# A change to a kernel

A Trainium2 kernel in raw Bass. Each change is traced through the code before it is run; then its result is given, and at the end why.

## The inputs

From the reference program:

~~~python
kernel_name = 'mk_seq_postln_d2_jaxref_r4_1926a8'
~~~

The reference program's inputs, by name, type and shape:

~~~text
L0_attn_x: float32 [4, 1024, 256]
L0_attn_conv_weight: float32 [256, 1, 4]
L0_attn_conv_bias: float32 [256]
L0_attn_Wr_w: float32 [256, 256]
L0_attn_Wr_b: float32 [256]
L0_attn_Wi_w: float32 [256, 256]
L0_attn_Wi_b: float32 [256]
L0_attn_log_a: float32 [256]
L0_attn_out_w: float32 [256, 256]
L0_attn_norm_w: float32 [256]
L0_ffn_W1: float32 [256, 1024]
L0_ffn_b1: float32 [1024]
L0_ffn_W2: float32 [1024, 256]
L0_ffn_b2: float32 [256]
L1_attn_in_proj_w: float32 [512, 256]
L1_attn_conv_w: float32 [256, 1, 4]
L1_attn_conv_b: float32 [256]
L1_attn_x_proj_w: float32 [33, 256]
L1_attn_dt_proj_w: float32 [256, 1]
L1_attn_dt_proj_b: float32 [256]
L1_attn_A_log: float32 [256, 16]
L1_attn_out_proj_w: float32 [256, 256]
L1_ffn_w1: float32 [256, 1024]
L1_ffn_b1: float32 [1024]
L1_ffn_w2: float32 [1024, 256]
L1_ffn_b2: float32 [256]
~~~

## The kernel

This version passes the check below. Parts that the changes do not touch are left out, as marked.

~~~python
from contextlib import ExitStack
from dataclasses import dataclass
from itertools import accumulate
import concourse.bass as bass
from concourse import mybir
from concourse.alu_op_type import AluOpType as ALU
ACT = mybir.ActivationFunctionType
F32 = mybir.dt.float32
F32R = mybir.dt.float32r
P = 128
D = 256
H = D // P
L = 1024
NSEQ = 4
T = 512
# ... lines 16 to 20 left out
FF = 1024
FB = FF // P
# ... lines 23 to 34 left out
CONV_W, CONV_B, WR_B, WI_B, LOG_A = 0, 4, 5, 6, 7
MCONV_W, MCONV_B, DT_W, DT_B, A_LOG = 8, 12, 13, 14, 15
# ... lines 37 to 43 stand in the diff
    i: int
    seq: int
# ... lines 46 to 69 left out
CHUNKS = cut()
NCHUNK = len(CHUNKS)
BLOCKS = [0, *accumulate(ch.nb for ch in CHUNKS)]
PAIRS = [0, *accumulate(ch.nj for ch in CHUNKS)]
SAVED = [0, *accumulate(0 if ch.closes else NS for ch in CHUNKS)]
def build(nc, xT, x, par, ffb, rows, gateT, outT, inT, xpT, opT, w1a, w2a, w1b, w2b, out):
    ctx = ExitStack()
    with ctx:
        def sb(name, shape, dt=F32):
            return ctx.enter_context(nc.sbuf_tensor(name, shape, dt))
        def bank(name):
            return ctx.enter_context(nc.psum_tensor(name, [P, T], F32))
        def sem(name):
            return ctx.enter_context(nc.semaphore(name))
# ... lines 84 to 90 left out
        half_bias = sb("half_bias", [P, H, 2])
# ... lines 92 to 96 left out
        gate_w = sb("gate_w", [P, H, 2 * D])
# ... lines 98 to 105 left out
        conv = sb("conv", [P, H, T])
        tg = sb("tg", [P, 2 * H, T])
# ... lines 108 to 135 left out
        x3T = tg[:, 0:H, :]
        st6 = sb("st6", [P, TB, 6])
        mv = sb("mv", [P, TB, 2])
        row_st6 = sb("row_st6", [P, FB, 6])
        row_mv = sb("row_mv", [P, FB, 2])
# ... lines 141 to 145 left out
        pA = [bank("pA0"), bank("pA1")]
        pC = [bank("pC0"), bank("pC1")]
        pS = ctx.enter_context(nc.psum_tensor("pS", [P, 2, H, T], F32))
        def inputs(n):
            return pS[:, n % 2, :, :]
        def C_bank(n):
# ... lines 152 to 157 stand in the diff
            ln_om sq_ready d_ready g_ready b_ready h_scan out_mm sq_sum ms_ready rms_ready o_scaled o_weighed
            x1T_mm x1T_ready x1b_ready up0_mm relu0 down0_mm
            x2T_mm x2T_ready x_mm z_mm hist_ready xi_ready mconv_first mtap_ready mconv_sum tz_ready zz_ready tcv_ready v_ready
# ... lines 161 to 163 left out
        S = {n: sem(n) for n in names}
        weight_loaded = {n: sem(f"{n}_loaded") for n in "gate xp out w1_0 w2_0 in op w1_1 w2_1".split()}
        xt_loaded = [sem(f"xt_loaded{n}") for n in range(2)]
        sum_ready, ms_row, ve_ready, rstd_ready, norm_ready = (
            [sem(f"{k}{n}") for n in range(4)] for k in ("sum_ready", "ms_row", "ve", "rstd_ready", "norm"))
        LN_GATE, LN_PREP, LN_Y, LN_OUT = range(4)
# ... lines 170 to 183 left out
        def conv_done(eng, ch):
            if ch.i < EARLY:
                eng.wait_ge(S["conv_early"], H * PAD * (ch.i + 1))
            else:
                eng.wait_ge(S["conv_sum"], PAD * (ch.i + 1 - EARLY))
        @block.sync
        def _(sp):
# ... lines 191 to 193 left out
            def load(ch):
                if ch.i >= 2:
                    if ch.i - 2 < EARLY:
                        sp.wait_ge(S["conv_early"], H * PAD * (ch.i - 1))
                    else:
                        sp.wait_ge(S["tap_ready"], H * PAD * (ch.i - 1 - EARLY))
                sp.dma_start(xt[ch.side][:, :, 0:PAD + ch.T], xT[:, :, ch.seq, ch.t0:ch.t0 + PAD + ch.T]).then_inc(xt_loaded[ch.side], 16)
            def load_rows(ch):
                if ch.i > 0:
                    sp.wait_ge(sum_ready[LN_GATE], ch.i)
                g = ch.t0 // P
                sp.dma_start(xtok[:, 0:ch.nb, :], x_blocks[:, ch.seq, g:g + ch.nb, :]).then_inc(S["xtok_loaded"], 16)
            def store(ch):
                sp.wait_ge(norm_ready[LN_OUT], BLOCKS[ch.i + 1])
                g = ch.t0 // P
                sp.dma_start(out_blocks[:, ch.seq, g:g + ch.nb, :], x3b[:, 0:ch.nb, :]).then_inc(S["stored"], 16)
            def load_weights():
                def weight(n, dst, src):
                    sp.dma_start(dst, src.rearrange("(h k) n -> k h n", k=P)).then_inc(weight_loaded[n], 16)
                weight("gate", gate_w[:], gateT)
                sp.dma_start(ffb_sb[:], ffb[:]).then_inc(S["small_loaded"], 16)
                sp.dma_start(rows_sb[:], rows.rearrange("(o a) d -> o a d", o=1).to_broadcast([P, 3, D])).then_inc(S["small_loaded"], 16)
# ... lines 216 to 237 left out
        def _(pool):
# ... lines 239 to 249 left out
            def gate_scales(ch):
                c, nb, n = ch.i, ch.nb, LN_GATE
                pool.wait_ge(S["meanvar"], BLOCKS[c + 1])
                nc.gpsimd.tensor_tensor(ve[n][:, 0:nb], mv[:, 0:nb, 1], eps_rows[:, 0, 0:nb], ALU.add).then_inc(ve_ready[n], 1)
                nc.gpsimd.tensor_scalar(neg_mean[:, 0:nb], mv[:, 0:nb, 0], -1.0, None, ALU.mult).then_inc(S["neg_ready"], 1)
                pool.wait_ge(ve_ready[n], c + 1)
                nc.gpsimd.tensor_tensor(rstd[n][:, 0:nb], ve[n][:, 0:nb], minus_half[:, 0:nb], ALU.pow).then_inc(rstd_ready[n], 1)
                pool.wait_ge(S["neg_ready"], c + 1)
                pool.wait_ge(rstd_ready[n], c + 1)
                nc.gpsimd.tensor_tensor(shift[:, 0:nb], neg_mean[:, 0:nb], rstd[n][:, 0:nb], ALU.mult).then_inc(S["shift_ready"], 1)
            def row_scales(n, ch):
                c, nb = ch.i, ch.nb
                pool.wait_ge(ms_row[n], BLOCKS[c + 1])
# ... lines 263 to 265 left out
            def add_bias(n, layer, src, dst, done, ch):
                if ch.i == 0:
                    pool.wait_ge(S["b2_centred"], 2)
                pool.wait_ge(norm_ready[n], BLOCKS[ch.i + 1])
# ... lines 270 to 273 left out
            def conv_add(ch, k):
# ... lines 275 to 277 left out
                if k == 1:
                    pool.wait_ge(S["conv_first"], H * (ch.i + 1))
# ... lines 280 to 282 left out
                nc.gpsimd.tensor_tensor(conv[:, :, 0:ch.T], conv[:, :, 0:ch.T], tap[:, :, 0:ch.T], ALU.add).then_inc(S["conv_sum"], 1)
# ... lines 284 to 291 left out
            def inv_rms(ch):
                c, nb = ch.i, ch.nb
                pool.wait_ge(S["sq_sum"], BLOCKS[c + 1])
                nc.gpsimd.tensor_tensor(ms[:, 0:nb], ssq[:, 0:nb], eps_rows[:, 1, 0:nb], ALU.add).then_inc(S["ms_ready"], 1)
                pool.wait_ge(S["ms_ready"], c + 1)
                nc.gpsimd.tensor_tensor(rms[:, 0:nb], ms[:, 0:nb], minus_half[:, 0:nb], ALU.pow).then_inc(S["rms_ready"], 1)
            def rms_residual(ch):
                c = ch.i
                pool.wait_ge(S["o_scaled"], BLOCKS[c + 1])
# ... lines 301 to 306 left out
                nc.gpsimd.tensor_tensor(x1[:, 0:ch.nb, :], x1[:, 0:ch.nb, :], xtok[:, 0:ch.nb, :], ALU.add).then_inc(sum_ready[LN_GATE], 1)
# ... lines 308 to 316 left out
            def decay_steps(ch):
                c = ch.i
                pool.wait_ge(S["la_scan"], 2 * c + 2)
                nc.gpsimd.tensor_tensor(decay[:, :, 0:ch.T], st[:, 0:H, 1:1 + ch.T], st[:, 0:H, 0:ch.T], ALU.subtract).then_inc(S["dl_ready"], 1)
            def readout(ch, gate):
                if gate is not None:
                    conv_done(pool, gate)
# ... lines 324 to 330 left out
            def opening(ahead, gate, prep, scan, tail):
                if gate is not None:
                    decay_steps(gate)
# ... lines 334 to 365 stand in the diff
                save_carry(scan, 5)
                mconv_add(prep, 2)
                sum_states(scan, 6)
# ... lines 369 to 383 stand in the diff
                save_carry(scan, 12)
                sum_states(scan, 10)
                sum_states(scan, 11)
# ... lines 387 to 397 stand in the diff
                save_carry(scan, 1)
                readout(tail, gate)
                row_scales(LN_PREP, prep)
                sum_states(scan, 1)
# ... lines 402 to 408 stand in the diff
                save_carry(scan, 4)
# ... lines 410 to 417 left out
                inv_rms(gate)
                rms_residual(gate)
                save_carry(scan, 8)
                gate_scales(gate)
# ... lines 422 to 600 left out
        def _(act):
# ... lines 602 to 604 left out
            nc.scalar.mul(half_bias[:], par_sb[:, :, WR_B:WI_B + 1], 0.5).then_inc(S["hb_ready"], 1)
# ... lines 606 to 609 left out
            nc.scalar.activation(ls[:, 2, :], ls[:, 1, :], ACT.Ln, bias=1.0).then_inc(S["la_ln"], 1)
            act.wait_ge(S["hb_ready"], 1)
            def conv_first(ch):
                c = ch.i
                act.wait_ge(xt_loaded[ch.side], 16 * (c // 2 + 1))
                if ch.i > 0:
                    act.wait_ge(S["sq_sum"], BLOCKS[c])
                for h in range(H):
                    nc.scalar.activation(conv[:, h, 0:ch.T], xt[ch.side][:, h, 0:ch.T], ACT.Identity, bias=par_col(h, CONV_B),
                                         scale=par_col(h, CONV_W)).then_inc(S["conv_first"], 1)
            def conv_tap(ch, k, prep):
                if ch.i < EARLY:
                    return
                if k > 1:
                    act.wait_ge(S["conv_sum"], PAD * (ch.i - EARLY) + k - 1)
                elif prep is not None:
# ... lines 626 to 629 left out
            def gate_tanh(ch, w, h):
                c = ch.i
                j = H * w + h
# ... lines 633 to 639 stand in the diff
                    act.wait_ge(S["s_ready"], 2)
                act.wait_ge(S["gate_tanh"], 4 * ch.i + 2)
                for h in range(H):
                    nc.scalar.activation(decay[:, h, 0:ch.T], tg[:, h, 0:ch.T], ACT.Identity, bias=s4[:, h:h + 1],
                                         scale=s4[:, h:h + 1]).then_inc(S["lraw"], 1)
            def a_squared(ch):
                c = ch.i
                if ch.i == 0:
                    act.wait_ge(S["s_ready"], 2)
                act.wait_ge(S["gate_tanh"], 4 * c + 2)
                for h in range(H):
                    nc.scalar.activation(inj[:, h, 0:ch.T], tg[:, h, 0:ch.T], ACT.Exp, bias=s8[:, h:h + 1],
                                         scale=s8[:, h:h + 1]).then_inc(S["a2_ready"], 1)
            def decays(ch):
                act.wait_ge(S["dl_ready"], ch.i + 1)
                nc.scalar.activation(decay[:, :, 0:ch.T], decay[:, :, 0:ch.T], ACT.Exp).then_inc(S["d_ready"], 1)
            def root_ln(ch):
                act.wait_ge(S["om_clipped"], ch.i + 1)
                nc.scalar.activation(inj[:, :, 0:ch.T], inj[:, :, 0:ch.T], ACT.Ln, scale=-1.0).then_inc(S["ln_om"], 1)
            def root_exp(ch):
                act.wait_ge(S["ln_om"], ch.i + 1)
                nc.scalar.activation(inj[:, :, 0:ch.T], inj[:, :, 0:ch.T], ACT.Exp, scale=0.5).then_inc(S["sq_ready"], 1)
            def squares(ch):
                for b in range(ch.nb):
                    act.wait_ge(S["out_mm"], PAIRS[ch.i] + b // 2 + 1)
                    nc.scalar.activation(sq[:, b, :], pC[b // 2][:, b % 2 * D:b % 2 * D + D], ACT.Square, scale=D ** -0.5,
                                         accum_out=ssq[:, b:b + 1]).then_inc(S["sq_sum"], 1)
            def over_rms(ch):
                act.wait_ge(S["rms_ready"], ch.i + 1)
                for b in range(ch.nb):
                    nc.scalar.activation(x1[:, b, :], pC[b // 2][:, b % 2 * D:b % 2 * D + D], ACT.Copy,
                                         scale=rms[:, b:b + 1]).then_inc(S["o_scaled"], 1)
# ... lines 672 to 677 left out
            def row_squares(n, ch, rows, unused):
                if n == LN_Y and ch.i > 0:
                    act.wait_ge(S["stored"], 16 * ch.i)
                for b in range(ch.nb):
                    act.wait_ge(sum_ready[n], PAIRS[ch.i] + b // 2 + 1)
# ... lines 683 to 697 left out
            def relu(layer, ch, f, before=None):
                mm, done = ((S["up0_mm"], S["relu0"]), (S["up1_mm"], S["relu1"]))[layer]
                if f == 0 and before is not None:
                    act.wait_ge((S["down1_mm"], S["down0_mm"])[layer], PAIRS[before.i + 1])
                if ch.i == 0 and layer == 0 and f == 0:
                    act.wait_ge(S["small_loaded"], 32)
                act.wait_ge(mm, FB * ch.i + f + 1)
                nc.scalar.activation(hT[:, f, 0:ch.T], pA[f % 2][:, 0:ch.T], ACT.Relu,
                                     bias=ffb_sb[:, layer, f:f + 1]).then_inc(done, 1)
            def mconv_input(ch, h):
# ... lines 708 to 711 left out
                nc.scalar.copy(xi[:, h, PAD:PAD + ch.T], pA[h][:, 0:ch.T]).then_inc(S["xi_ready"], 1)
            def mconv_first(ch, tail):
                if tail is not None:
                    act.wait_ge(S["op_mm"], PAIRS[tail.i + 1])
# ... lines 716 to 719 left out
            def mconv_tap(ch, k):
                c = ch.i
                if k > 1:
                    act.wait_ge(S["mconv_sum"], PAD * (ch.i - MEARLY) + k - 1)
# ... lines 724 to 728 left out
            def z_tanh(ch, h):
                act.wait_ge(S["z_mm"], H * ch.i + h + 1)
                nc.scalar.activation(zz[ch.side][:, h, 0:ch.T], pC[h][:, 0:ch.T], ACT.Tanh, scale=0.5).then_inc(S["tz_ready"], 1)
            def mconv_tanh(ch):
                if ch.i < MEARLY:
                    act.wait_ge(S["mconv_early"], H * PAD * (ch.i + 1))
                else:
                    act.wait_ge(S["mconv_sum"], PAD * (ch.i + 1 - MEARLY))
                nc.scalar.activation(v[:, :, 0:ch.T], cv[:, :, 0:ch.T], ACT.Tanh, scale=0.5).then_inc(S["tcv_ready"], 1)
            def x_proj_high(ch):
                act.wait_ge(S["xp_mm"], ch.i + 1)
                nc.scalar.mul(stack[ch.side][0:NXK, 0:ch.T], pA[0][0:NXK, 0:ch.T], 0.5).then_inc(S["stack_hi"], 1)
# ... lines 741 to 761 left out
            def opening(ahead, gate, prep, scan, tail):
                if gate is not None:
                    gate_tanh(gate, 0, 0)
                    gate_tanh(gate, 0, 1)
                    log_decay(gate)
                    gate_tanh(gate, 1, 0)
                    a_squared(gate)
                    gate_tanh(gate, 1, 1)
                    decays(gate)
# ... lines 771 to 827 stand in the diff
                relu(0, gate, 3)
                relu(0, gate, 4)
                relu(0, gate, 5)
# ... lines 831 to 854 stand in the diff
                mconv_tap(prep, 1)
                z_tanh(prep, 0)
                z_tanh(prep, 1)
                mconv_tap(prep, 2)
# ... lines 859 to 871 stand in the diff
                state_decay(scan, 11)
# ... lines 873 to 883 stand in the diff
                relu(0, gate, 4)
# ... lines 885 to 917 stand in the diff
                mconv_tap(prep, 1)
# ... lines 919 to 928 left out
                squares(gate)
# ... lines 930 to 1174 left out
        def _(dve):
# ... lines 1176 to 1201 left out
            def row_stats(ch):
                dve.wait_ge(sum_ready[LN_GATE], ch.i + 1)
                for b in range(ch.nb):
                    V.bn_stats(st6[:, b, :], x1[:, b, :]).then_inc(S["stats"], 1)
            def row_moments(ch):
                dve.wait_ge(S["stats"], BLOCKS[ch.i + 1])
                for b in range(ch.nb):
                    V.bn_aggr(mv[:, b, :], st6[:, b, :]).then_inc(S["meanvar"], 1)
# ... lines 1210 to 1226 left out
            def centre_op(ch):
                if ch.i == 0:
                    dve.wait_ge(S["w2_centred"], FB)
                    centre(weight_loaded["op"], 16, lambda k: op_w[:, k, :], H, 2 + FB, S["op_centred"], 0.5)
            def centre_w2_1(ch):
                if ch.i == 0:
                    dve.wait_ge(S["op_centred"], H)
                    centre(weight_loaded["w2_1"], 16, lambda k: w2[1][:, k, :], FB, 2 + FB + H, S["w2_centred"])
                    dve.wait_ge(S["w2_centred"], 2 * FB)
            def residual(n, ch, j, mm, bank_, res, y):
                dve.wait_ge(mm, PAIRS[ch.i] + j + 1)
                rows_ = ch.pair(j)
                nb = rows_.stop - rows_.start
                V.tensor_tensor(y[:, rows_, :], bank_[:, 0:nb * D].rearrange("p (b d) -> p b d", b=nb),
                                res[:, rows_, :], ALU.add).then_inc(sum_ready[n], 1)
            def conv_early(ch):
                if ch.i >= EARLY:
                    return
                dve.wait_ge(S["conv_first"], H * (ch.i + 1))
                for k in range(1, TAPS):
                    for h in range(H):
                        if k > 1:
                            dve.wait_ge(S["conv_early"], H * (PAD * ch.i + k - 2) + h + 1)
                        V.scalar_tensor_tensor(out=conv[:, h, 0:ch.T], in0=xt[ch.side][:, h, k:k + ch.T], scalar=par_col(h, CONV_W + k),
                                               in1=conv[:, h, 0:ch.T], op0=ALU.mult, op1=ALU.add).then_inc(S["conv_early"], 1)
# ... lines 1252 to 1259 left out
            def clip_log_decay(ch):
                if ch.opens:
                    V.memset(st[:, :, 0:1], 0.0).then_inc(S["seeded"], 1)
                else:
                    end = CHUNKS[ch.i - 1].T
                    V.tensor_copy(st[:, :, 0:1], st[:, :, end:end + 1]).then_inc(S["seeded"], 1)
                dve.wait_ge(S["lraw"], H * (ch.i + 1))
                V.tensor_scalar(decay[:, :, 0:ch.T], decay[:, :, 0:ch.T], CLIP_A_LOG, None, ALU.max).then_inc(S["l_clipped"], 1)
            def log_A(ch):
                c = ch.i
                dve.wait_ge(S["seeded"], c + 1)
                dve.wait_ge(S["l_clipped"], c + 1)
                for h in range(H):
                    V.tensor_tensor_scan(st[:, h, 1:1 + ch.T], decay[:, h, 0:ch.T], clip[:].to_broadcast([P, ch.T]), st[:, h, 0:1],
                                         ALU.add, ALU.max).then_inc(S["la_scan"], 1)
            def a2_minus_1(ch):
                c = ch.i
                dve.wait_ge(S["a2_ready"], 2 * c + 2)
                V.tensor_scalar(inj[:, :, 0:ch.T], inj[:, :, 0:ch.T], 1.0, -1e-6, ALU.subtract, ALU.min).then_inc(S["om_clipped"], 1)
            def gate_input(ch):
                c = ch.i
                dve.wait_ge(S["gate_tanh"], 4 * c + 4)
                V.scalar_tensor_tensor(out=tg[:, H:, 0:ch.T], in0=tg[:, H:, 0:ch.T], scalar=1.0, in1=conv[:, :, 0:ch.T],
                                       op0=ALU.add, op1=ALU.mult).then_inc(S["g_ready"], 1)
            def scaled_input(ch):
                c = ch.i
                dve.wait_ge(S["g_ready"], c + 1)
                dve.wait_ge(S["sq_ready"], c + 1)
                V.scalar_tensor_tensor(out=tg[:, H:, 0:ch.T], in0=tg[:, H:, 0:ch.T], scalar=0.5, in1=inj[:, :, 0:ch.T],
                                       op0=ALU.mult, op1=ALU.mult).then_inc(S["b_ready"], 1)
            def recurrence(ch):
# ... lines 1291 to 1296 stand in the diff
            def history(ch):
                if 0 < ch.i <= MEARLY:
                    dve.wait_ge(S["mconv_early"], H * PAD * ch.i)
                elif ch.i > 0:
                    dve.wait_ge(S["mtap_ready"], H * PAD * (ch.i - MEARLY))
# ... lines 1302 to 1306 left out
            def z_silu(ch, h):
                dve.wait_ge(S["tz_ready"], 2 * ch.i + h + 1)
                V.scalar_tensor_tensor(out=zz[ch.side][:, h, 0:ch.T], in0=zz[ch.side][:, h, 0:ch.T], scalar=1.0, in1=pC[h][:, 0:ch.T],
                                       op0=ALU.add, op1=ALU.mult).then_inc(S["zz_ready"], 1)
# ... lines 1311 to 1357 left out
            def add_ffn0(ch, j, tail):
# ... lines 1359 to 1362 left out
                residual(LN_PREP, ch, j, S["down0_mm"], pC[j], x1b, x2[ch.side])
# ... lines 1364 to 1371 left out
            def opening(ahead, gate, prep, scan, tail):
                if gate is not None:
                    centre_b2(gate)
                    clip_log_decay(gate)
                    log_A(gate)
                    a2_minus_1(gate)
                    gate_input(gate)
# ... lines 1379 to 1408 stand in the diff
                state_input(prep, 1)
# ... lines 1410 to 1421 stand in the diff
                state_input(prep, 4)
# ... lines 1423 to 1426 left out
            def entry(ahead, gate, prep, scan, tail):
                history(prep)
# ... lines 1429 to 1445 stand in the diff
                state_scan(scan, 6, 1)
# ... lines 1447 to 1454 left out
                state_scan(scan, 8, 1)
# ... lines 1456 to 1463 stand in the diff
                state_scan(scan, 10, 0)
# ... lines 1465 to 1484 left out
                dt_x(prep)
# ... lines 1486 to 1491 stand in the diff
                state_scan(scan, 0, 1)
# ... lines 1493 to 1506 left out
                state_scan(scan, 3, 0)
# ... lines 1508 to 1528 stand in the diff
                state_scan(scan, 6, 1)
# ... lines 1530 to 1541 left out
                row_stats(gate)
                row_moments(gate)
# ... lines 1544 to 1854 left out
        def _(pe):
            pe.wait_ge(S["ident_ready"], 1)
            pe.wait_ge(S["sel_ready"], 1)
            def channel_major(ch, dst, w, lo, src, done):
                for k in range(H):
                    mm = nc.tensor.matmul(dst[:, 0:ch.T], w[:, k, lo:lo + dst.shape[0]], src(k)[:, 0:ch.T], start=k == 0, stop=k == H - 1)
                mm.then_inc(done, 1)
            def token_block(dst, j, b, src, w, nk):
                t0 = (2 * j + b) * P
                for k in range(nk):
                    mm = nc.tensor.matmul(dst[:, b * D:b * D + D], src(k, t0), w[:, k, :], start=k == 0, stop=k == nk - 1)
# ... lines 1866 to 1874 left out
            def weight(ch, *names):
                if ch.i == 0:
                    for n in names:
                        pe.wait_ge(weight_loaded[n], 32 if n == "xp" else 16)
            def centred(ch, n):
                if ch.i == 0:
# ... lines 1881 to 1898 stand in the diff
                    token_major(ch, pC[j], j, lambda k, t0: st[:, H + k, 1 + t0:1 + t0 + P], out_w, H, S["out_mm"])
            def x1_transpose(ch, h, prep, tail):
# ... lines 1901 to 1903 left out
                if h == 1 and tail is not None:
# ... lines 1905 to 1910 stand in the diff
            def up(layer, ch, f, prep=None):
                c = ch.i
                xT_, xT_ready, relu, done = ((x1T, S["x1T_ready"], S["relu0"], S["up0_mm"]),
                                             (x3T, S["x3T_ready"], S["relu1"], S["up1_mm"]))[layer]
                if f == 0:
                    weight(ch, f"w1_{layer}")
                    pe.wait_ge(xT_ready, H * c + H)
                if layer == 1 and f < 2:
                    if prep is not None:
                        pe.wait_ge(S["xi_ready"], H * prep.i + f + 1)
                    else:
                        pe.wait_ge(S["dt_ready"], H * NCHUNK)
                        pe.wait_ge(S["relu1"], FB * c)
                if f >= 2:
                    pe.wait_ge(relu, FB * c + f - 1)
                channel_major(ch, pA[f % 2][:], w1[layer], f * P, lambda k: xT_[:, k, :], done)
            def down(layer, ch, j, b, gate=None, prep=None, tail=None):
                relu, done = ((S["relu0"], S["down0_mm"]), (S["relu1"], S["down1_mm"]))[layer]
                if 2 * j + b >= ch.nb:
                    return
# ... lines 1931 to 1936 stand in the diff
                    pe.wait_ge(S["zz_ready"], H * (prep.i + 1))
                pe.wait_ge(relu, FB * ch.i + FB)
                mm = token_block(pC[j], j, b, lambda k, t0: hT[:, k, t0:t0 + P], w2[layer], FB)
                if b == 1 or 2 * j + b + 1 == ch.nb:
                    mm.then_inc(done, 1)
            def x2_transpose(ch, h, gate):
                c = ch.i
                pe.wait_ge(norm_ready[LN_PREP], BLOCKS[c + 1])
                if gate is not None:
                    pe.wait_ge(S["gate_tanh"], 4 * gate.i + h + 3)
                else:
                    pe.wait_ge(S["relu0"], FB * (c + 1))
                    pe.wait_ge(S["dt_ready"], H * c)
                to_channel_major(ch, pA[h], x2[ch.side], h, S["x2T_mm"])
            def in_proj_x(ch, h):
                if h == 0:
                    weight(ch, "in")
# ... lines 1954 to 1959 stand in the diff
            def x_proj(ch, tail):
                c = ch.i
                weight(ch, "xp")
                if tail is not None:
                    pe.wait_ge(S["relu1"], FB * tail.i + FB - 1)
# ... lines 1965 to 1967 left out
                channel_major(ch, pA[0][0:NXK, :], xp_w, 0, lambda k: v[:, k, :], S["xp_mm"])
# ... lines 1969 to 1971 left out
            def dt_row(ch):
                pe.wait_ge(S["stack_ready"], ch.i + 1)
                spread(pA[0], ch, 2 * NS).then_inc(S["s_mm"], 1)
            def spread_B(ch, n):
# ... lines 1976 to 1981 stand in the diff
            def spread_C(ch, n):
                pe.wait_ge(S["h_ready"], UNITS * ch.i + H * n + 1)
                spread(C_bank(n), ch, NS + n).then_inc(S["C_mm"], 1)
            def out_proj1(ch, prep):
# ... lines 1986 to 1988 left out
                if prep is not None:
                    pe.wait_ge(sum_ready[LN_PREP], PAIRS[prep.i + 1])
                else:
                    pe.wait_ge(sum_ready[LN_OUT], PAIRS[c])
                for j in range(ch.nj):
                    token_major(ch, pC[j], j, lambda k, t0: yg[:, k, t0:t0 + P], op_w, H, S["op_mm"])
            def x3_transpose(ch, h):
                pe.wait_ge(norm_ready[LN_Y], BLOCKS[ch.i + 1])
                to_channel_major(ch, pC[h], x3, h, S["x3T_mm"])
            def opening(ahead, gate, prep, scan, tail):
                if gate is not None:
                    gate_mm(gate, 0, 0)
                    gate_mm(gate, 0, 1)
# ... lines 2002 to 2007 stand in the diff
                    up(0, gate, 1)
# ... lines 2009 to 2013 left out
                    up(0, gate, 7)
# ... lines 2015 to 2031 stand in the diff
                spread_B(prep, 1)
# ... lines 2033 to 2048 left out
                spread_B(prep, 4)
                spread_C(prep, 3)
# ... lines 2051 to 2062 stand in the diff
                spread_B(scan, 6)
                in_proj_x(prep, 0)
                in_proj_x(prep, 1)
                in_proj_z(prep, 0, tail)
                spread_C(scan, 5)
# ... lines 2068 to 2074 stand in the diff
                x_proj(prep, tail)
                spread_C(scan, 8)
# ... lines 2077 to 2092 left out
                up(0, gate, 4)
                spread_C(scan, 13)
# ... lines 2095 to 2100 stand in the diff
                down(0, gate, 0, 0, tail=tail)
# ... lines 2102 to 2108 stand in the diff
                spread_B(scan, 2)
# ... lines 2110 to 2121 stand in the diff
                spread_C(scan, 4)
# ... lines 2123 to 2455 left out
~~~

## The check

Each version is built for the chip and then run in the instruction-level simulator with its race detector on. The run must end, and the outputs must be finite and agree with the reference within bounds. A version can fail by a data race, a semaphore race, a deadlock, NaN or inf, wrong values, a read of memory that it has not written, or a refusal by the build. The simulator fills memory that was never written with NaN and refuses most reads of bytes that still belong to an earlier tile. The race detector takes semaphore waits and drains, with what follows from them, as order. Queue order serves between TensorE's matmuls and transposes, except in the row-tile case below; on another engine it does not order a compute instruction's write after an earlier compute instruction's read, whatever the distance. It also counts as data races, when nothing orders them, two engines on one PSUM bank and 32-partition quadrant, reads included; two matmuls from different row tiles of one tiling mode into one bank and quadrant; and two Pool instructions in which different Q7 cores both read or both write the same 16 partitions, the cores being counted from each operand's start partition. A wait on an engine's compute instruction covers its earlier compute instructions. Most reads of SBUF or PSUM bytes last written under another tensor's name are refused, padding included.

## Change 1, to the kernel above

~~~diff
--- before.py
+++ after.py
@@ -37,7 +37,8 @@
 NPAR = A_LOG + NS
 SPLITS = ((256, 256, 512), (512, 512), (512, 512), (512, 384, 128))
 ENTRY = 2
-EARLY, MEARLY = 2, 1
+EARLY, MEARLY = 4, 1
+FIRST = 3
 LAGS = LAG_AHEAD, LAG_GATE, LAG_PREP, LAG_SCAN, LAG_TAIL = -1, 0, 1, 2, 3
 @dataclass(frozen=True)
 class Chunk:
@@ -152,6 +153,8 @@
             return pS[:, n % 2, 0, :]
         def B_bank(n):
             return pS[:, n % 2, 1, :]
+        def gate_bank(ch, w, h):
+            return pS[:, w, h, :] if ch.i < FIRST else pA[h][:]
         names = """stats meanvar neg_ready shift_ready centre_stats centre_mean b2_centred op_centred w2_centred ident_zeroed ident_ready const_ready par_loaded small_loaded xp_zeroed sel_ready
             hb_ready la_neg la_exp la_ln ls_w ls_m ls_p ls_sum s_ready A_exp A_ready
             conv_first conv_early mconv_early tap_ready conv_sum gate_mm gate_tanh lraw l_clipped seeded la_scan dl_ready a2_ready om_clipped
@@ -334,32 +337,28 @@
                     inv_rms(gate)
                     rms_residual(gate)
                     gate_scales(gate)
-                conv_add(ahead, 1)
-                if gate is not None:
                     add_bias(LN_GATE, 0, x1, x1b, S["x1b_ready"], gate)
-                conv_add(ahead, 2)
-                conv_add(ahead, 3)
+                    decay_steps(ahead)
             def filling(ahead, gate, prep, scan, tail):
                 row_scales(LN_PREP, prep)
-                decay_steps(gate)
                 inv_rms(gate)
                 rms_residual(gate)
                 gate_scales(gate)
-                conv_add(ahead, 1)
                 add_bias(LN_GATE, 0, x1, x1b, S["x1b_ready"], gate)
+                decay_steps(ahead)
                 save_carry(prep, 0)
                 save_carry(prep, 1)
                 sum_states(prep, 1)
-                conv_add(ahead, 2)
                 save_carry(prep, 2)
-                conv_add(ahead, 3)
                 sum_states(prep, 2)
                 save_carry(prep, 3)
                 sum_states(prep, 3)
                 save_carry(prep, 4)
             def entry(ahead, gate, prep, scan, tail):
                 row_scales(LN_PREP, prep)
-                decay_steps(gate)
+                inv_rms(gate)
+                rms_residual(gate)
+                gate_scales(gate)
                 sum_states(scan, 4)
                 mconv_add(prep, 1)
                 sum_states(scan, 5)
@@ -369,15 +368,10 @@
                 save_carry(scan, 6)
                 save_carry(scan, 7)
                 mconv_add(prep, 3)
-                inv_rms(gate)
-                rms_residual(gate)
                 save_carry(scan, 8)
-                gate_scales(gate)
                 save_carry(scan, 9)
                 sum_states(scan, 7)
-                conv_add(ahead, 1)
                 save_carry(scan, 10)
-                conv_add(ahead, 2)
                 sum_states(scan, 8)
                 save_carry(scan, 11)
                 sum_states(scan, 9)
@@ -387,11 +381,11 @@
                 sum_states(scan, 12)
                 save_carry(scan, 13)
                 save_carry(scan, 14)
-                conv_add(ahead, 3)
                 sum_states(scan, 13)
                 sum_states(scan, 14)
                 save_carry(scan, 15)
                 add_bias(LN_GATE, 0, x1, x1b, S["x1b_ready"], gate)
+                decay_steps(ahead)
             def second(ahead, gate, prep, scan, tail):
                 save_carry(scan, 0)
                 sum_states(tail, NS - 1)
@@ -402,7 +396,6 @@
                 row_scales(LN_Y, tail)
                 save_carry(scan, 2)
                 sum_states(scan, 2)
-                decay_steps(gate)
                 save_carry(scan, 3)
                 sum_states(scan, 3)
                 sum_states(scan, 4)
@@ -633,7 +626,7 @@
                 if j == 0 and ch.i > 0:
                     act.wait_ge(S["h_scan"], H * c)
                 act.wait_ge(S["gate_mm"], 4 * c + j + 1)
-                nc.scalar.activation(tg[:, j, 0:ch.T], pA[h][:, 0:ch.T], ACT.Tanh, bias=half_bias[:, h, w:w + 1],
+                nc.scalar.activation(tg[:, j, 0:ch.T], gate_bank(ch, w, h)[:, 0:ch.T], ACT.Tanh, bias=half_bias[:, h, w:w + 1],
                                      scale=0.5).then_inc(S["gate_tanh"], 1)
             def log_decay(ch):
                 if ch.i == 0:
@@ -771,57 +764,60 @@
                     root_ln(gate)
                     root_exp(gate)
                     squares(gate)
+                conv_first(ahead)
+                if gate is not None:
                     over_rms(gate)
-                conv_first(ahead)
-                conv_tap(ahead, 1, prep)
-                if gate is not None:
+                    gate_tanh(ahead, 0, 0)
+                    gate_tanh(ahead, 0, 1)
+                    log_decay(ahead)
+                    gate_tanh(ahead, 1, 0)
+                    a_squared(ahead)
+                    gate_tanh(ahead, 1, 1)
                     normalize_gate(gate)
                     to_channel_major(S["x1T_mm"], pA[0], x1T, S["x1T_ready"], gate, 0)
                     to_channel_major(S["x1T_mm"], pA[1], x1T, S["x1T_ready"], gate, 1)
                     relu(0, gate, 0, tail)
-                conv_tap(ahead, 2, prep)
-                if gate is not None:
                     relu(0, gate, 1)
+                    decays(ahead)
+                    root_ln(ahead)
+                    root_exp(ahead)
                     relu(0, gate, 2)
                     relu(0, gate, 3)
                     relu(0, gate, 4)
                     relu(0, gate, 5)
                     relu(0, gate, 6)
                     relu(0, gate, 7)
-                conv_tap(ahead, 3, prep)
             def filling(ahead, gate, prep, scan, tail):
-                gate_tanh(gate, 0, 0)
                 row_squares(LN_PREP, prep, x2[prep.side], x1T_rows)
-                gate_tanh(gate, 0, 1)
-                log_decay(gate)
-                gate_tanh(gate, 1, 0)
-                a_squared(gate)
+                squares(gate)
+                conv_first(ahead)
+                over_rms(gate)
                 normalize(LN_PREP, prep, x2[prep.side])
                 to_channel_major(S["x2T_mm"], pA[0], x1T, S["x2T_ready"], prep, 0)
-                gate_tanh(gate, 1, 1)
-                decays(gate)
                 to_channel_major(S["x2T_mm"], pA[1], x1T, S["x2T_ready"], prep, 1)
-                root_ln(gate)
-                root_exp(gate)
                 mconv_input(prep, 0)
                 mconv_input(prep, 1)
                 mconv_first(prep, tail)
+                gate_tanh(ahead, 0, 0)
+                gate_tanh(ahead, 0, 1)
+                log_decay(ahead)
+                gate_tanh(ahead, 1, 0)
+                a_squared(ahead)
+                gate_tanh(ahead, 1, 1)
                 z_tanh(prep, 0)
                 z_tanh(prep, 1)
-                squares(gate)
                 mconv_tanh(prep)
-                over_rms(gate)
-                conv_first(ahead)
                 x_proj_high(prep)
-                conv_tap(ahead, 1, prep)
                 step_sizes(prep)
                 normalize_gate(gate)
                 to_channel_major(S["x1T_mm"], pA[0], x1T, S["x1T_ready"], gate, 0)
                 to_channel_major(S["x1T_mm"], pA[1], x1T, S["x1T_ready"], gate, 1)
                 state_decay(prep, 0)
                 relu(0, gate, 0, tail)
-                conv_tap(ahead, 2, prep)
                 relu(0, gate, 1)
+                decays(ahead)
+                root_ln(ahead)
+                root_exp(ahead)
                 state_decay(prep, 1)
                 state_decay(prep, 2)
                 relu(0, gate, 2)
@@ -831,24 +827,17 @@
                 relu(0, gate, 6)
                 relu(0, gate, 7)
                 state_decay(prep, 3)
-                conv_tap(ahead, 3, prep)
                 state_decay(prep, 4)
                 state_decay(prep, 5)
             def entry(ahead, gate, prep, scan, tail):
                 row_squares(LN_PREP, prep, x2[prep.side], x1T_rows)
-                gate_tanh(gate, 0, 0)
-                gate_tanh(gate, 0, 1)
-                log_decay(gate)
-                gate_tanh(gate, 1, 0)
+                squares(gate)
+                conv_first(ahead)
+                over_rms(gate)
                 normalize(LN_PREP, prep, x2[prep.side])
                 to_channel_major(S["x2T_mm"], pA[0], x1T, S["x2T_ready"], prep, 0)
-                a_squared(gate)
-                gate_tanh(gate, 1, 1)
                 state_decay(scan, 6)
                 to_channel_major(S["x2T_mm"], pA[1], x1T, S["x2T_ready"], prep, 1)
-                decays(gate)
-                root_ln(gate)
-                root_exp(gate)
                 mconv_input(prep, 0)
                 mconv_input(prep, 1)
                 mconv_first(prep, tail)
@@ -859,13 +848,9 @@
                 state_decay(scan, 7)
                 state_decay(scan, 8)
                 mconv_tap(prep, 3)
-                squares(gate)
                 state_decay(scan, 9)
                 mconv_tanh(prep)
-                over_rms(gate)
-                conv_first(ahead)
                 x_proj_high(prep)
-                conv_tap(ahead, 1, prep)
                 step_sizes(prep)
                 state_decay(scan, 10)
                 normalize_gate(gate)
@@ -873,11 +858,9 @@
                 state_decay(scan, 12)
                 to_channel_major(S["x1T_mm"], pA[0], x1T, S["x1T_ready"], gate, 0)
                 to_channel_major(S["x1T_mm"], pA[1], x1T, S["x1T_ready"], gate, 1)
-                conv_tap(ahead, 2, prep)
                 relu(0, gate, 0, tail)
                 state_decay(scan, 13)
                 relu(0, gate, 1)
-                conv_tap(ahead, 3, prep)
                 relu(0, gate, 2)
                 state_decay(scan, 14)
                 relu(0, gate, 3)
@@ -885,33 +868,33 @@
                 relu(0, gate, 5)
                 relu(0, gate, 6)
                 state_decay(scan, 15)
+                gate_tanh(ahead, 0, 0)
+                gate_tanh(ahead, 0, 1)
+                log_decay(ahead)
+                gate_tanh(ahead, 1, 0)
+                a_squared(ahead)
+                gate_tanh(ahead, 1, 1)
+                decays(ahead)
+                root_ln(ahead)
+                root_exp(ahead)
                 relu(0, gate, 7)
             def second(ahead, gate, prep, scan, tail):
                 seed_x3(tail)
                 state_decay(scan, 0)
                 state_decay(scan, 1)
                 row_squares(LN_PREP, prep, x2[prep.side], x1T_rows)
-                gate_tanh(gate, 0, 0)
                 state_decay(scan, 2)
                 state_decay(scan, 3)
                 row_squares(LN_Y, tail, x3, x3b)
-                gate_tanh(gate, 0, 1)
-                log_decay(gate)
-                gate_tanh(gate, 1, 0)
                 normalize(LN_PREP, prep, x2[prep.side])
                 state_decay(scan, 4)
                 to_channel_major(S["x2T_mm"], pA[0], x1T, S["x2T_ready"], prep, 0)
-                a_squared(gate)
-                gate_tanh(gate, 1, 1)
                 normalize(LN_Y, tail, x3)
                 state_decay(scan, 5)
                 x3_channel_major(tail, 0, gate)
                 x3_channel_major(tail, 1, gate)
                 state_decay(scan, 6)
                 to_channel_major(S["x2T_mm"], pA[1], x1T, S["x2T_ready"], prep, 1)
-                decays(gate)
-                root_ln(gate)
-                root_exp(gate)
                 mconv_input(prep, 0)
                 mconv_input(prep, 1)
                 mconv_first(prep, tail)
@@ -1291,6 +1274,8 @@
                 c = ch.i
                 dve.wait_ge(S["d_ready"], c + 1)
                 dve.wait_ge(S["b_ready"], c + 1)
+                if c > 0:
+                    dve.wait_ge(S["out_mm"], PAIRS[c])
                 for h in range(H):
                     V.tensor_tensor_scan(st[:, H + h, 1:1 + ch.T], decay[:, h, 0:ch.T], tg[:, H + h, 0:ch.T], st[:, H + h, 0:1],
                                          ALU.mult, ALU.add).then_inc(S["h_scan"], 1)
@@ -1379,30 +1364,36 @@
                     scaled_input(gate)
                     recurrence(gate)
                     centre_w2_0(gate)
+                conv_early(ahead)
+                if gate is not None:
                     row_stats(gate)
                     row_moments(gate)
-                conv_early(ahead)
+                    clip_log_decay(ahead)
+                    log_A(ahead)
+                    a2_minus_1(ahead)
+                    gate_input(ahead)
+                    scaled_input(ahead)
+                    recurrence(ahead)
             def filling(ahead, gate, prep, scan, tail):
                 centre_b2(gate)
                 centre_w2_0(gate)
-                centre_op(prep)
-                centre_w2_1(prep)
                 history(prep)
                 add_ffn0(prep, 0, tail)
-                clip_log_decay(gate)
-                log_A(gate)
-                a2_minus_1(gate)
-                gate_input(gate)
-                scaled_input(gate)
-                recurrence(gate)
+                conv_early(ahead)
+                row_stats(gate)
+                row_moments(gate)
                 z_silu(prep, 0)
                 z_silu(prep, 1)
                 mconv_early(prep)
                 mconv_silu(prep)
+                clip_log_decay(ahead)
+                log_A(ahead)
+                a2_minus_1(ahead)
+                gate_input(ahead)
                 x_proj_low(prep)
-                row_stats(gate)
-                row_moments(gate)
                 dt_x(prep)
+                scaled_input(ahead)
+                recurrence(ahead)
                 state_input(prep, 0)
                 state_scan(prep, 0, 0)
                 state_scan(prep, 0, 1)
@@ -1410,12 +1401,13 @@
                 state_scan(prep, 1, 0)
                 state_output(prep, 0)
                 state_scan(prep, 1, 1)
+                centre_op(prep)
                 state_input(prep, 2)
                 state_scan(prep, 2, 0)
                 state_output(prep, 1)
                 state_scan(prep, 2, 1)
+                centre_w2_1(prep)
                 state_input(prep, 3)
-                conv_early(ahead)
                 state_scan(prep, 3, 0)
                 state_output(prep, 2)
                 state_scan(prep, 3, 1)
@@ -1429,17 +1421,14 @@
                 add_ffn0(prep, 0, tail)
                 if prep.nj == 2:
                     add_ffn0(prep, 1, tail)
-                clip_log_decay(gate)
-                log_A(gate)
-                a2_minus_1(gate)
                 state_scan(scan, 5, 0)
-                gate_input(gate)
                 state_output(scan, 4)
                 state_scan(scan, 5, 1)
+                conv_early(ahead)
                 state_input(scan, 6)
                 state_scan(scan, 6, 0)
-                scaled_input(gate)
-                recurrence(gate)
+                row_stats(gate)
+                row_moments(gate)
                 state_output(scan, 5)
                 z_silu(prep, 0)
                 z_silu(prep, 1)
@@ -1456,8 +1445,6 @@
                 state_input(scan, 9)
                 state_scan(scan, 9, 0)
                 x_proj_low(prep)
-                row_stats(gate)
-                row_moments(gate)
                 state_output(scan, 8)
                 state_scan(scan, 9, 1)
                 state_input(scan, 10)
@@ -1486,6 +1473,12 @@
                 state_output(scan, 14)
                 state_input(prep, 0)
                 state_scan(scan, 15, 1)
+                clip_log_decay(ahead)
+                log_A(ahead)
+                a2_minus_1(ahead)
+                gate_input(ahead)
+                scaled_input(ahead)
+                recurrence(ahead)
             def second(ahead, gate, prep, scan, tail):
                 state_scan(scan, 0, 0)
                 state_output(tail, 15)
@@ -1508,21 +1501,15 @@
                 state_output(scan, 2)
                 state_scan(scan, 3, 1)
                 state_input(scan, 4)
-                clip_log_decay(gate)
                 state_scan(scan, 4, 0)
-                log_A(gate)
                 state_output(scan, 3)
                 state_scan(scan, 4, 1)
                 state_input(scan, 5)
-                a2_minus_1(gate)
                 state_scan(scan, 5, 0)
-                gate_input(gate)
                 state_output(scan, 4)
                 state_scan(scan, 5, 1)
                 state_input(scan, 6)
                 state_scan(scan, 6, 0)
-                scaled_input(gate)
-                recurrence(gate)
                 state_output(scan, 5)
                 z_silu(prep, 0)
                 z_silu(prep, 1)
@@ -1881,18 +1868,23 @@
                     pe.wait_ge(*{"w2_0": (S["w2_centred"], FB), "op": (S["op_centred"], H), "w2_1": (S["w2_centred"], 2 * FB)}[n])
             def gate_mm(ch, w, h):
                 c = ch.i
-                if w == 0:
+                if w == 0 and h == 0:
+                    weight(ch, "gate")
+                    conv_done(pe, ch)
+                if c < FIRST:
+                    if c > 0:
+                        pe.wait_ge(S["gate_tanh"], 4 * (c - 1) + H * w + h + 1)
+                elif w == 0:
                     if h == 0:
-                        weight(ch, "gate")
-                        conv_done(pe, ch)
-                        if c > 0:
-                            pe.wait_ge(S["relu0"], FB * c)
+                        pe.wait_ge(S["relu0"], FB * c)
                 else:
                     pe.wait_ge(S["gate_tanh"], 4 * c + h + 1)
-                channel_major(ch, pA[h][:], gate_w, w * D + h * P, lambda k: conv[:, k, :], S["gate_mm"])
+                channel_major(ch, gate_bank(ch, w, h), gate_w, w * D + h * P, lambda k: conv[:, k, :], S["gate_mm"])
             def out_proj0(ch, prep):
                 weight(ch, "out")
-                if prep is not None:
+                if prep is not None and ch.i < FIRST:
+                    pe.wait_ge(sum_ready[LN_PREP], PAIRS[ch.i])
+                elif prep is not None:
                     pe.wait_ge(S["zz_ready"], H * (prep.i + 1))
                 pe.wait_ge(S["h_scan"], H * (ch.i + 1))
                 for j in range(ch.nj):
@@ -1905,6 +1897,8 @@
                     pe.wait_ge(S["relu1"], FB * (tail.i + 1))
                 elif h == 1 and prep is not None:
                     pe.wait_ge(S["xi_ready"], H * (prep.i + 1))
+                if h == 0 and 0 < c < FIRST:
+                    pe.wait_ge(S["z_mm"], H * c)
                 pe.wait_ge(S["gate_tanh"], 4 * c + 4)
                 pe.wait_ge(norm_ready[LN_GATE], BLOCKS[c + 1])
                 to_channel_major(ch, pA[h], x1, h, S["x1T_mm"])
@@ -1931,6 +1925,8 @@
                 centred(ch, f"w2_{layer}")
                 if layer == 0 and tail is not None:
                     pe.wait_ge(sum_ready[LN_OUT], PAIRS[tail.i + 1])
+                if layer == 0 and 0 < ch.i < FIRST:
+                    pe.wait_ge(S["zz_ready"], H * ch.i)
                 if layer == 1 and gate is not None:
                     pe.wait_ge(S["o_scaled"], BLOCKS[gate.i + 1])
                 elif layer == 1 and prep is not None:
@@ -1954,6 +1950,8 @@
                     pe.wait_ge(S["x2T_ready"], H * ch.i + H)
                 channel_major(ch, pA[h][:], in_w, h * P, lambda k: x1T[:, k, :], S["x_mm"])
             def in_proj_z(ch, h, tail):
+                if ch.i + 1 < FIRST:
+                    pe.wait_ge(S["o_scaled"], BLOCKS[ch.i + 2])
                 if tail is not None:
                     pe.wait_ge(S["x3T_ready"], H * tail.i + h + 1)
                 channel_major(ch, pC[h][:], in_w, (H + h) * P, lambda k: x1T[:, k, :], S["z_mm"])
@@ -1976,6 +1974,8 @@
                 c = ch.i
                 if n == 0:
                     pe.wait_ge(S["stack_ready"], c + 1)
+                if c == 0 and n < 2:
+                    pe.wait_ge(S["gate_tanh"], 4 * FIRST)
                 if NS * c + n >= 2:
                     pe.wait_ge(S["h_ready"], UNITS * c + H * (n - 1))
                 spread(B_bank(n), ch, n).then_inc(S["B_mm"], 1)
@@ -2002,6 +2002,10 @@
                     gate_mm(gate, 1, 0)
                     gate_mm(gate, 1, 1)
                     out_proj0(gate, prep)
+                    gate_mm(ahead, 0, 0)
+                    gate_mm(ahead, 0, 1)
+                    gate_mm(ahead, 1, 0)
+                    gate_mm(ahead, 1, 1)
                     x1_transpose(gate, 0, prep, tail)
                     x1_transpose(gate, 1, prep, tail)
                     up(0, gate, 0)
@@ -2015,17 +2019,17 @@
                     down(0, gate, 0, 0, tail=tail)
                     down(0, gate, 0, 1)
             def filling(ahead, gate, prep, scan, tail):
-                gate_mm(gate, 0, 0)
-                gate_mm(gate, 0, 1)
-                gate_mm(gate, 1, 0)
-                gate_mm(gate, 1, 1)
+                out_proj0(gate, prep)
                 x2_transpose(prep, 0, gate)
                 x2_transpose(prep, 1, gate)
                 in_proj_x(prep, 0)
                 in_proj_x(prep, 1)
+                gate_mm(ahead, 0, 0)
+                gate_mm(ahead, 0, 1)
+                gate_mm(ahead, 1, 0)
+                gate_mm(ahead, 1, 1)
                 in_proj_z(prep, 0, tail)
                 in_proj_z(prep, 1, tail)
-                out_proj0(gate, prep)
                 x_proj(prep, tail)
                 dt_row(prep)
                 spread_B(prep, 0)
@@ -2051,12 +2055,9 @@
                 down(0, gate, 0, 1)
                 spread_B(prep, 5)
             def entry(ahead, gate, prep, scan, tail):
-                gate_mm(gate, 0, 0)
                 down(0, prep, 1, 0)
                 down(0, prep, 1, 1)
-                gate_mm(gate, 0, 1)
-                gate_mm(gate, 1, 0)
-                gate_mm(gate, 1, 1)
+                out_proj0(gate, prep)
                 x2_transpose(prep, 0, gate)
                 spread_C(scan, 4)
                 x2_transpose(prep, 1, gate)
@@ -2068,7 +2069,6 @@
                 spread_B(scan, 7)
                 spread_C(scan, 6)
                 in_proj_z(prep, 1, tail)
-                out_proj0(gate, prep)
                 spread_B(scan, 8)
                 spread_C(scan, 7)
                 spread_B(scan, 9)
@@ -2095,6 +2095,10 @@
                 up(0, gate, 5)
                 up(0, gate, 6)
                 up(0, gate, 7)
+                gate_mm(ahead, 0, 0)
+                gate_mm(ahead, 0, 1)
+                gate_mm(ahead, 1, 0)
+                gate_mm(ahead, 1, 1)
                 spread_B(scan, 15)
                 spread_C(scan, 14)
                 spread_B(prep, 0)
@@ -2102,7 +2106,6 @@
                 down(0, gate, 0, 1)
                 spread_C(scan, 15)
             def second(ahead, gate, prep, scan, tail):
-                gate_mm(gate, 0, 0)
                 spread_B(scan, 1)
                 down(0, prep, 1, 0)
                 spread_C(scan, 0)
@@ -2110,12 +2113,9 @@
                 down(0, prep, 1, 1)
                 spread_C(scan, 1)
                 out_proj1(tail, prep)
-                gate_mm(gate, 0, 1)
                 spread_B(scan, 3)
                 spread_C(scan, 2)
-                gate_mm(gate, 1, 0)
                 spread_B(scan, 4)
-                gate_mm(gate, 1, 1)
                 x2_transpose(prep, 0, gate)
                 spread_C(scan, 3)
                 spread_B(scan, 5)
~~~

### Trace

1. Hunks in order.
- Constants: `EARLY` 2 to 4, `FIRST = 3`.
- `gate_bank`: gate products of chunks 0 to 2 move from `pA` to the four banks of `pS`.
- Pool: `decay_steps` moves from `gate` to `ahead`; `conv_add(ahead, …)` goes in opening, filling and entry; `inv_rms`, `rms_residual` and `gate_scales` come earlier in entry.
- ACT: `gate_tanh` reads `gate_bank`; the gate chain (`tg`, `decay`, `inj`) runs for `ahead` in opening, filling and entry, and leaves second; the `conv_tap` calls go.
- DVE: `recurrence` gains a wait on `out_mm`; the gate chain (`st`, `decay`, `inj`, `tg`) moves to `ahead`; `conv_early` comes earlier; `centre_op` and `centre_w2_1` come later.
- PE: `gate_mm` has new waits; `out_proj0`, `x1_transpose`, `down`, `in_proj_z` and `spread_B` gain or change waits; `gate_mm(ahead, …)` is placed in opening, filling and entry, and `gate_mm(gate, …)` leaves second.

2. Which chunk does each stage function see? `LAGS` is -1, 0, 1, 2, 3 for ahead, gate, prep, scan, tail, so step s has ahead s+1, gate s, prep s-1, scan s-2. Opening allows a missing gate and has no prep work before step 1; filling uses prep but no scan; entry uses scan, and `ENTRY = 2`. So opening serves s = -1 and 0, filling s = 1 (ahead 2, gate 1, prep 0), entry s = 2 (ahead 3, gate 2, prep 1, scan 0), second s = 3. The dispatch lines are left out, but `spread_B` agrees: in filling, chunk 0 waits for `gate_tanh` at `4 * FIRST` = 12, which is three chunks. With `EARLY` 4, chunks 0 to 3 convolve on DVE, so dropping the taps in these steps is consistent.

3. Opening, s = 0. PE runs gates of chunk 0 into `pS`, then `out_proj0(0)`, then gates of chunk 1. Could chunk 1 overwrite `pS` before tanh has read it? `pe.wait_ge(S["gate_tanh"], 4 * (c - 1) + H * w + h + 1)` asks 1, 2, 3, 4, one per bank, in the order ACT produces them. `conv` is rewritten by `conv_first(1)` only after `sq_sum` reaches `BLOCKS[1]`, which lies behind `out_mm`, `h_scan` and `g_ready`. That orders it after the old readers.

4. State buffers across chunks 0 and 1. `gate_tanh(1, 0, 0)` waits `h_scan` at 2, so `tg`, `decay` and `inj` of chunk 0 are consumed. `clip_log_decay(1)` follows `row_stats(0)`, which waits `sum_ready[LN_GATE]`, downstream of `o_scaled`, `out_mm` and `h_scan`; the copied end column of `st` is therefore complete. The new scan over `st[:, H + h, …]` would race with `out_proj0(0)`, and `dve.wait_ge(S["out_mm"], PAIRS[c])` closes that. The ACT `decays(1)` waits `dl_ready` 2, from Pool's `decay_steps(ahead)`, which follows `add_bias(0)`; its `norm_ready` comes from `normalize_gate(0)`, earlier on ACT. No cycle there.

5. Filling, `pC` and `pA`. Without a gate in `pA`, does `x2_transpose(0, 0, 1)` hit an unread relu input? It waits `norm_ready[LN_PREP]`, downstream of `down0_mm`, and `down` waits `relu0` at 8, so all relu reads of chunk 0 have ended. `out_proj0(1)` writes `pC[0]` after `sum_ready[LN_PREP]` 1; chunks 0 and 1 have 256 tokens, so one pair each. `in_proj_z(0)` then waits `o_scaled` at `BLOCKS[2]`, after `over_rms(1)` read `pC[0]`. `down(0, 1, …)` waits `zz_ready` 2. These hand-overs are covered.

6. Filling, `pS`. Gates of chunk 2 wait for tanh counts 5 to 8. The first two `spread_B` calls wait for 12, so ACT has left all four banks. On ACT, `gate_tanh(2, …)` stands before `z_tanh`, and on PE `gate_mm(2, …)` stands before `in_proj_z`: the same order. It needs `conv_early(2)`, which on DVE follows `history(0)` and `add_ffn0(0, 0)`. Consistent. The relative place of `spread_C` and `up(0, gate, 1)` in filling is left out, so nothing is concluded about it.

7. Entry: chunk 3 is the first with c = 3, not below `FIRST`, so `gate_bank` returns `pA[h]`, shared with `up(0, 2, f)`. PE issues `up(0, gate, 7)` and then `gate_mm(ahead, 0, 0)`. In that call `c < FIRST` is false, `w == 0` and `h == 0`, so it executes `pe.wait_ge(S["relu0"], FB * c)`, with `FB` = 8 and c = 3: 24.

8. Who brings `relu0` to 24? `relu` increments `done` by 1 per call, eight calls per chunk. Chunks 0 and 1 give 16. In entry, chunk 2's calls 0 to 6 give 23. The 24th is `relu(0, gate, 7)`. Where is it on ACT? The changed list reads `relu(0, gate, 6)`, `state_decay(scan, 15)`, `gate_tanh(ahead, 0, 0)`, the rest of that chain through `root_exp(ahead)`, and only then `relu(0, gate, 7)`.

9. What does `gate_tanh(3, 0, 0)` wait for? `act.wait_ge(S["gate_mm"], 4 * c + j + 1)` is 13. Chunks 0 to 2 supply 12, and the 13th increment belongs to `gate_mm(3, 0, 0)`, which is held at `relu0` 24. The Trainium skill's PSUM page says ScalarE's queue is strict FIFO, so `relu(0, gate, 7)` cannot pass the blocked tanh. Each engine's wait stands in front of the other's increment: PE needs 24 and stays at 23; ACT needs 13 and stays at 12.

10. Can anything break the cycle? The guard has no exception for `ahead`, and the printed users of `relu0` show no other increment than `relu` with layer 0. TensorE's early weight load does not help, since the skill's TensorE page says the matmuls stay in program order. Nor do DVE or Pool supply either count: `clip_log_decay(3)` waits on `lraw`, behind the same blocked tanh, and `down(0, 2, …)` on PE is behind the blocked matmul. The wait of 24 comes from code where the gate ran one step later, after relu 7 had been issued.

11. Remaining places, briefly. In second, the waits of `x2_transpose(2, h, 3)` ask `gate_tanh` 15 and 16, which entry should have produced; that step is never reached. `in_proj_z(1)` in entry asks `o_scaled` at `BLOCKS[3]`, and `over_rms(2)` now precedes `z_tanh(prep, 0)` on ACT, which is sound. No data race was found in the printed lines of the earlier steps.

12. Weighing: the steps before entry trace clean where printed. The ACT and PE cycle in entry does not depend on timing: on every schedule PE stops at `relu0` 24 and ACT at `gate_mm` 13. The forecast is a deadlock while chunk 3's gate is being computed.

Verdict before the run: it deadlocks (chance of passing: 3 in 100).

### Result

The version deadlocked.

~~~text
DeadlockException: Deadlock detected!
simulate(): machine quiescent with 53 timeline(s) still parked — deadlock:
  core 0 I-1622: parked on SemWait { wait: SyncWait { sync_type: semaphore, id: 132, ant_name: Some("gate_mm"), wait_mode: sem_ge_imm, wait_value: Some(13), wait_reg: None }, receive_overhead_ns: 8 }
  core 0 I-287: parked on SemWait { wait: SyncWait { sync_type: semaphore, id: 184, ant_name: Some("hC_ready"), wait_mode: sem_ge_imm, wait_value: Some(15), wait_reg: None }, receive_overhead_ns: 8 }
  core 0 I-3974: parked on SemWait { wait: SyncWait { sync_type: semaphore, id: 178, ant_name: Some("B_mm"), wait_mode: sem_ge_imm, wait_value: Some(16), wait_reg: None }, receive_overhead_ns: 7 }
[cut]
~~~

## Trying a fix

Steps 7 to 9 of the trace found this fault: `gate_mm` parked at 13 is the tanh of chunk 3, ahead of `relu(0, gate, 7)` on ACT, while PE needs `relu0` 24. The parked `B_mm` 16 is DVE's `state_input(scan, 15)`, which waits for `spread_B(scan, 15)`, behind those matmuls. The repair must issue relu 7 first.

~~~diff
--- before.py
+++ after.py
@@ -869,4 +869,5 @@
                 relu(0, gate, 6)
                 state_decay(scan, 15)
+                relu(0, gate, 7)
                 gate_tanh(ahead, 0, 0)
                 gate_tanh(ahead, 0, 1)
@@ -878,5 +879,4 @@
                 root_ln(ahead)
                 root_exp(ahead)
-                relu(0, gate, 7)
             def second(ahead, gate, prep, scan, tail):
                 seed_x3(tail)
~~~

Relu 7 needs only `up0_mm` 24, which PE produces before `gate_mm(ahead, 0, 0)`. `relu0` then reaches 24, and chunk 3 alternates matmul and tanh as counted. `decays(ahead)` still waits through Pool for the last scans, whose `spread_B` calls now issue. Opening and filling use `pS` and have no such wait. The new risk is a race or a wrong count in step 3 or later, which the deadlock hid; the printed waits look sufficient. Chance of passing: 80 in 100.

The patched version passed the check.

The run confirms that the moved call ends the deadlock and that no second fault stood behind it in the simulator; the patched version was not run on a chip. The patch cures the fault: it adds no wait and keeps all of the early gate work, giving up only the place of `relu(0, gate, 7)` after the chain. Lowering PE's wait to 23 would not do, as `gate_mm(ahead, 0, 1)` overwrites the `pA[1]` that relu 7 reads.

## Why change 1 failed

A cumulative wait is met only if its last increment is issued on the other in-order engine before anything that depends on the waiter. The rule comes from the code's counts and the skill's statement that ScalarE is strict FIFO and TensorE matmuls stay in order. Before the change, `gate_mm(gate, 0, 0)` ran a step later, after relu 7. A chip would hang too; not run there.

The trace in hindsight. The forecast was right. Steps 7 to 10 decided it, and they hold; the parked wait confirms the ACT side. Step 4 is wrong that the scan of chunk 1 would race with `out_proj0(0)` without the new wait. As the same step says, `row_stats(0)` waits for `sum_ready[LN_GATE]`, which lies behind `out_mm`, and the scan follows `row_stats(0)` on DVE, so the order was there already. This does not touch the forecast. Step 2 inferred the stage schedule with the dispatch lines left out, and the parked value fits it. The doubt left open in step 6 about `spread_C` in filling is eased by the patched version, which leaves that function alone and passes. The trace named no second fault, and none showed.

To carry over. When a stage is moved one pipeline step earlier, recount each of its cumulative waits and check that the last increment each needs is issued, on the other in-order engine, ahead of anything that depends on that wait.
